# A change to a kernel

A Trainium2 kernel in Tile for eight cores. Each change is traced through the code before it is run; then its result is given, and at the end why.

## The inputs

From the reference program:

~~~python
kernel_name = 'mk_adaln_d1_jaxref_r8_a389e4'
~~~

The reference program's inputs, by name, type and shape, before any split over the cores:

~~~text
L0_attn_x: bfloat16 [16, 512, 128]
L0_attn_wq: bfloat16 [128, 128]
L0_attn_bq: bfloat16 [128]
L0_attn_wk: bfloat16 [128, 128]
L0_attn_bk: bfloat16 [128]
L0_attn_wv: bfloat16 [128, 128]
L0_attn_bv: bfloat16 [128]
L0_attn_wo: bfloat16 [128, 128]
L0_attn_bo: bfloat16 [128]
L0_ffn_gate_w: bfloat16 [8, 128]
L0_ffn_w1: bfloat16 [8, 128, 128]
L0_ffn_w2: bfloat16 [8, 128, 128]
L0_ffn_w3: bfloat16 [8, 128, 128]
L0_ffn_w1s: bfloat16 [1, 128, 128]
L0_ffn_w2s: bfloat16 [1, 128, 128]
L0_ffn_w3s: bfloat16 [1, 128, 128]
L0_c: bfloat16 [16, 128]
L0_wmod: bfloat16 [128, 768]
~~~

## The kernel

This version passes the check below.

~~~python
from contextlib import ExitStack
from concourse import bass_isa, mybir
import concourse.bass as bass
import concourse.tile as tile
from concourse.libnrt import ArmIdentity
from concourse.replica_groups import get_dma_mask_from_physical
F32 = mybir.dt.float32
BF16 = mybir.dt.bfloat16
ACTF = mybir.ActivationFunctionType
ALU = mybir.AluOpType
AX = mybir.AxisListType
ET = mybir.EngineType
PSUM = bass.MemoryType.PSUM
NB = 2
S = 512
D = 128
H = 16
NW = 8
PAD = 32
NE = 8
BIG = -1.0e30
L_HI, L_LO = 1.0e28, 1.0e-30
SHIFT = 40.0
EPS = 1e-5
SCALE = 8 ** -0.5
NC = 8
ARMS = 256
def _chip(k):
    a = ArmIdentity(k, n=ARMS)
    return [m for m in range(ARMS) if m // 128 == k // 128 and ArmIdentity(m, n=ARMS).pa.rid == a.pa.rid]
_ROUTES = {}
def _route(k, rank):
    if (k, rank) not in _ROUTES:
        src = ArmIdentity(k, n=ARMS).pa
        to = next(a.pa for a in (ArmIdentity(m, n=ARMS) for m in _chip(k)) if a.logical % NC == rank)
        _ROUTES[k, rank] = to, (get_dma_mask_from_physical(src.phys, to.phys) if src.phys != to.phys else 0)
    return _ROUTES[k, rank]
def input_shard_spec():
    c8 = ("core_a", "core_b", "hbm")
    return {"L0_attn_x": (c8, None, None), "L0_c": (c8, None)}
def kernel(tc, ins, outs):
    with ExitStack() as ctx:
        _body(ctx, tc, tc.nc, ins, outs[0])
def _body(ctx, tc, nc, ins, out):
    ent = ctx.enter_context
    cst = ent(tc.tile_pool(name="cst", bufs=1))
    wk = ent(tc.tile_pool(name="wk", bufs=2))
    sp = ent(tc.tile_pool(name="sp", bufs=2, space=PSUM))
    mp = ent(tc.tile_pool(name="mp", bufs=3, space=PSUM))
    pp = ent(tc.tile_pool(name="pp", bufs=1, space=PSUM))
    V, A, T, G = nc.vector, nc.scalar, nc.tensor, nc.gpsimd
    def ct(name, shape, dt=BF16):
        return cst.tile(shape, dt, name=name)
    x = ins["L0_attn_x"]
    xl0 = ct("xl0", [128, 4, D])
    xt = [ct(f"xt{b}", [128, 4, D]) for b in range(NB)]
    cc_ = ct("cc", [128, 2])
    cols = ct("cols", [128, 4])
    gwT = ct("gwT", [128, 8])
    wmod = ct("wmod", [128, 768])
    wsq = ct("wsq", [128, 4, 128])
    w1 = ct("w1", [128, NE + 1, 128])
    w2 = ct("w2", [128, NE + 1, 128])
    w3 = ct("w3", [128, NE + 1, 128])
    ident = ct("ident", [128, 128])
    sel = ct("sel", [128, 64])
    amask = ct("amask", [128, 3, 128])
    bmask = ct("bmask", [128, 8, 64])
    hmask = ct("hmask", [128, 8], F32)
    hmaskw = ct("hmaskw", [128, 8, 64])
    ones1 = ct("ones1", [1, 128])
    onesq = ct("onesq", [128, 128])
    zer = ct("zer", [128, 512])
    epst = ct("epst", [128, 1], F32)
    colf = ct("colf", [128, 4], F32)
    mod = ct("mod", [128, 6, 2], F32)
    gsc = ct("gsc", [128, 2, 2], F32)
    wT = ct("wT", [128, 4, 128])
    sc = ct("sc", [128, 2], F32)
    schi = ct("schi", [128, 2])
    sclo = ct("sclo", [128, 2])
    woG = [ct(f"woG{b}", [128, 128]) for b in range(NB)]
    w2G = [ct(f"w2G{b}", [128, NE + 1, 128]) for b in range(NB)]
    gbr = ct("gbr", [128, 2, 128])
    brow = [ct(f"brow{b}", [1, 128]) for b in range(NB)]
    hT = [ct(f"hT{b}", [128, S + 2 * PAD]) for b in range(NB)]
    kT = [ct(f"kT{b}", [128, S + 2 * PAD]) for b in range(NB)]
    q = [ct(f"q{b}", [128, S]) for b in range(NB)]
    qx = [ct(f"qx{b}", [128, NW, 8, 64]) for b in range(NB)]
    vt = [ct(f"vt{b}", [128, NW, 8, 18]) for b in range(NB)]
    onz = [ct(f"onz{i}", [128, 2, 8, 16]) for i in range(2)]
    rla = ct("rla", [128, NB, NW, 8], F32)
    oT = [ct(f"oT{b}", [128, S]) for b in range(NB)]
    y = [ct(f"y{b}", [128, 4, 128], F32) for b in range(NB)]
    h2T = [ct(f"h2T{b}", [128, 4, 128]) for b in range(NB)]
    gg = [ct(f"gg{b}", [128, 4, NE]) for b in range(NB)]
    gT = [ct(f"gT{b}", [NE, 512]) for b in range(NB)]
    gbs = [ct(f"gbs{b}", [128, NE + 1, 512]) for b in range(NB)]
    xg = [ct(f"xg{b}", [128, NE + 1, 512]) for b in range(NB)]
    ob = [ct(f"ob{b}", [128, 4, 128]) for b in range(NB)]
    xh = {k: ct(f"xh{k}", [128, 4, 128]) for k in ("a0", "a1", "m0", "m1")}
    st = {k: ct(f"st{k}", [128, 4, 6], F32) for k in xh}
    mv = {k: ct(f"mv{k}", [128, 4, 2], F32) for k in xh}
    rs = {k: ct(f"rs{k}", [128, 4], F32) for k in xh}
    nm = {k: ct(f"nm{k}", [128, 4], F32) for k in xh}
    def dma(o, i):
        nc.sync.dma_start(out=o, in_=i)
    def loads():
        xa = x[0].rearrange("(j p) d -> p j d", p=128)
        dma(xl0[:, 0:2], xa[:, 0:2])
        dma(cc_[:], ins["L0_c"].rearrange("b d -> d b"))
        dma(wmod[:, 0:256], ins["L0_wmod"][:, 0:256])
        dma(xl0[:, 2:4], xa[:, 2:4])
        dma(wsq[:, 0, :], ins["L0_attn_wq"][:, :])
        dma(wsq[:, 1, :], ins["L0_attn_wk"][:, :])
        dma(cols[:, 0:1], ins["L0_attn_bq"].rearrange("(d o) -> d o", o=1))
        dma(cols[:, 1:2], ins["L0_attn_bk"].rearrange("(d o) -> d o", o=1))
        dma(wsq[:, 2, :], ins["L0_attn_wv"][:, :])
        dma(xt[1][:], x[1].rearrange("(p j) d -> p j d", j=4))
        dma(wmod[:, 256:768], ins["L0_wmod"][:, 256:768])
        dma(wsq[:, 3, :], ins["L0_attn_wo"][:, :])
        dma(cols[:, 2:3], ins["L0_attn_bv"].rearrange("(d o) -> d o", o=1))
        dma(cols[:, 3:4], ins["L0_attn_bo"].rearrange("(d o) -> d o", o=1))
        dma(xt[0][:], x[0].rearrange("(p j) d -> p j d", j=4))
        dma(gwT[:], ins["L0_ffn_gate_w"].rearrange("e d -> d e"))
        for t, n in ((w1, "w1"), (w3, "w3"), (w2, "w2")):
            dma(t[:, 0, :], ins["L0_ffn_" + n + "s"][0])
            dma(t[:, 1:9, :], ins["L0_ffn_" + n].rearrange("e d h -> d e h"))
    def consts1():
        V.memset(zer[:], 0.0)
        V.memset(epst[:], EPS)
        G.memset(ident[:], 0.0)
        G.affine_select(out=ident[:], in_=ident[:], pattern=[[-1, 128]], compare_op=ALU.not_equal,
                        fill=1.0, base=0, channel_multiplier=1)
        V.memset(ones1[:], 1.0)
        V.memset(onesq[:], 1.0)
        V.memset(amask[:, 1, :], SHIFT / SCALE / -BIG)
        V.tensor_tensor(sel[:], ident[:, 0:64], ident[:, 64:128], ALU.add)
        V.tensor_scalar(bmask[:], sel[:].unsqueeze(1).to_broadcast([128, 8, 64]), BIG, None, ALU.mult)
        for hb in (0, 64):
            am = amask[hb:hb + 64, 1, :]
            G.affine_select(out=am, in_=am, pattern=[[1, 128]], compare_op=ALU.is_ge,
                            fill=1.0, base=0, channel_multiplier=-1)
            G.affine_select(out=am, in_=am, pattern=[[-1, 128]], compare_op=ALU.is_ge,
                            fill=1.0, base=64, channel_multiplier=1)
        for t in (hT[0], kT[0]):
            G.memset(t[:, 0:PAD], 0.0)
            G.memset(t[:, PAD + S:], 0.0)
        G.tensor_copy(amask[:, 0, :], amask[:, 1, :])
        G.memset(amask[:, 0, 0:32], 1.0)
        G.tensor_copy(amask[:, 2, :], amask[:, 1, :])
        G.memset(amask[:, 2, 96:128], 1.0)
        for b in range(NB):
            G.memset(vt[b][:, :, :, 16:17], 1.0)
        for t in onz:
            G.memset(t[:], 0.0)
        for t in (hT[1], kT[1]):
            G.memset(t[:, 0:PAD], 0.0)
            G.memset(t[:, PAD + S:], 0.0)
    def consts2():
        V.tensor_reduce(hmask[:], sel[:].rearrange("p (j d) -> p j d", d=8), AX.X, ALU.add)
        V.tensor_copy(hmaskw[:], hmask[:].unsqueeze(2).to_broadcast([128, 8, 64]))
    def bn(k, src, js):
        for j in js:
            V.bn_stats(st[k][:, j, :], src[:, j, :])
    def aggr(k, js):
        for j in js:
            V.bn_aggr(mv[k][:, j, :], st[k][:, j, :])
    def rstd(k, js):
        sl = slice(js[0], js[-1] + 1)
        A.activation(rs[k][:, sl], mv[k][:, sl, 1], ACTF.Ln, bias=epst[:])
        A.activation(rs[k][:, sl], rs[k][:, sl], ACTF.Exp, scale=-0.5)
    nwt = {}
    def newton(k):
        if k not in nwt:
            nwt[k] = [ct(f"{n}{k}", [128, 4], F32) for n in ("nu", "num", "ny", "nt")]
        u, um, yy, t = nwt[k]
        I32 = mybir.dt.int32
        out = [
            lambda: V.tensor_scalar(u[:], mv[k][:, :, 1], EPS, None, ALU.add),
            lambda: V.tensor_scalar(um[:], u[:], -0.5, None, ALU.mult),
            lambda: V.tensor_scalar(t[:].bitcast(I32), u[:].bitcast(I32), 1, None, ALU.logical_shift_right),
            lambda: V.tensor_scalar(yy[:].bitcast(I32), t[:].bitcast(I32), -1, 0x5f3759df, ALU.mult, ALU.add),
        ]
        for i in range(2):
            dst = rs[k] if i == 1 else yy
            out += [
                lambda: V.tensor_tensor(t[:], yy[:], yy[:], ALU.mult),
                lambda: V.tensor_tensor(t[:], t[:], um[:], ALU.mult),
                lambda dst=dst: V.scalar_tensor_tensor(dst[:], t[:], 1.5, yy[:], ALU.add, ALU.mult),
            ]
        return out
    def norm_v(k, src, js):
        for j in js:
            V.tensor_scalar(xh[k][:, j, :], src[:, j, :], mv[k][:, j, 0:1], rs[k][:, j:j + 1],
                            ALU.subtract, ALU.mult)
    def norm_g(k, src, js):
        sl = slice(js[0], js[-1] + 1)
        G.tensor_tensor(nm[k][:, sl], mv[k][:, sl, 0], rs[k][:, sl], ALU.mult)
        G.tensor_scalar(nm[k][:, sl], nm[k][:, sl], -1.0, None, ALU.mult)
        for j in js:
            G.tensor_scalar(xh[k][:, j, :], src[:, j, :], rs[k][:, j:j + 1], nm[k][:, j:j + 1],
                            ALU.mult, ALU.add)
    def xposes(k, js):
        ps = mp.tile([128, 4, 128], BF16, name="xhT", tag="m")
        for j in js:
            T.transpose(ps[:, j, :], xh[k][:, j, :], ident[:])
        return ps
    def silu_c1():
        A.activation(sc[:], cc_[:], ACTF.Exp, scale=-1.0)
        V.tensor_scalar(sc[:], sc[:], 1.0, None, ALU.add)
    def silu_c2():
        V.reciprocal(sc[:], sc[:])
    def silu_c3():
        V.tensor_tensor(schi[:], sc[:], cc_[:], ALU.mult)
    def silu_c4():
        V.tensor_tensor(sc[:], sc[:], cc_[:], ALU.mult)
    def silu_c5():
        V.tensor_tensor(sclo[:], sc[:], schi[:], ALU.subtract)
    mod2 = []
    def fill(n):
        f = mp.tile([128, 512], F32, name="fil", tag="m")
        for _ in range(n):
            T.matmul(f[:], lhsT=zer[:, 0:128], rhs=zer[:], start=True, stop=True)
    def mod_mm(blks, parts, pool, tag):
        ps = pool.tile([128, 6, 2], F32, name="mod_ps", tag=tag)
        for blk in blks:
            for k, s in enumerate(parts):
                T.matmul(ps[:, blk, :], lhsT=wmod[:, blk * 128:(blk + 1) * 128], rhs=s[:],
                         start=k == 0, stop=k == len(parts) - 1)
        return ps
    def qkv_half(h):
        cs = slice(PAD + 256 * h, PAD + 256 * h + 256)
        pq = mp.tile([128, 256], F32, name="pqh", tag="m")
        pk = mp.tile([128, 256], F32, name="pkh", tag="m")
        T.matmul(pk[:], lhsT=wT[:, 1, :], rhs=hT[0][:, cs], start=True, stop=True)
        T.matmul(pq[:], lhsT=wT[:, 0, :], rhs=hT[0][:, cs], start=True, stop=True)
        V.tensor_scalar(kT[0][:, cs], pk[:], colf[:, 1:2], None, ALU.add)
        A.activation(q[0][:, 256 * h:256 * h + 256], pq[:], ACTF.Identity, bias=colf[:, 0:1])
    def v_mm(b, w0, w1_):
        pv = mp.tile([128, 4, 8, 16], F32, name="pvp", tag="m")
        for w in range(w0, w1_):
            T.matmul(pv[:, w - w0], lhsT=hT[b][:, 64 * w:64 * w + 128], rhs=wT[:, 2, :], start=True, stop=True)
        return pv
    def qx_w(b, w, eng=V):
        eng.tensor_tensor(qx[b][:, w], q[b][:, 64 * w:64 * w + 64].unsqueeze(1).to_broadcast([128, 8, 64]),
                          hmaskw[:], ALU.mult)
    ptile, po_t = {}, {}
    def qk(g):
        b, w = divmod(g, NW)
        s = sp.tile([128, 2, 512], F32, name="s", tag="s")
        var = 0 if w == 0 else (2 if w == NW - 1 else 1)
        for gr in range(2):
            r = slice(64 * gr, 64 * gr + 64)
            T.matmul(s[:, gr, :], lhsT=kT[b][r, 64 * w:64 * w + 128], rhs=qx[b][r, w], start=True, stop=False)
        for gr in range(2):
            r = slice(64 * gr, 64 * gr + 64)
            T.matmul(s[:, gr, :], lhsT=amask[r, var, :], rhs=bmask[r], start=False, stop=True)
        return s
    def qk_exp(g):
        s = qk(g)
        p = wk.tile([128, 1024], BF16, name="p", tag="p", bufs=4)
        A.activation(p[:], s[:], ACTF.Exp, scale=SCALE)
        ptile[g] = p
    am8 = ct("am8", [128, NW, 128])
    rls = ct("rls", [128, NB, 8], F32)
    def slow_softmax(w, b):
        qf = qx[b][:].rearrange("p w h q -> p (w h q)")
        af = am8[:].rearrange("p w k -> p (w k)")
        vf = vt[b][:].rearrange("p w i c -> p (w i c)")
        cur = []
        for nm_, src, step, n in (("kw", kT[b][:], 64, 128), ("qw", qf, 512, 512), ("aw", af, 128, 128), ("vw", vf, 144, 144)):
            c = wk.tile([128, n], BF16, name="slow_" + nm_, tag="slow_" + nm_, bufs=1)
            V.tensor_copy(c[:], src[:, bass.ds(w * step, n)])
            cur.append(c)
        kw, qw, aw, vw = cur
        s = sp.tile([128, 2, 512], F32, name="s", tag="s")
        for gr in range(2):
            r = slice(64 * gr, 64 * gr + 64)
            T.matmul(s[:, gr, :], lhsT=kw[r], rhs=qw[r], start=True, stop=False)
        for gr in range(2):
            r = slice(64 * gr, 64 * gr + 64)
            T.matmul(s[:, gr, :], lhsT=aw[r], rhs=bmask[r], start=False, stop=True)
        sb = wk.tile([128, 1024], F32, name="slow_s", tag="slow_s", bufs=1)
        mx = wk.tile([128, 1024], F32, name="slow_m", tag="slow_m", bufs=1)
        p = wk.tile([128, 1024], BF16, name="slow_p", tag="slow_p", bufs=1)
        V.tensor_copy(sb[:], s[:].rearrange("p g n -> p (g n)"))
        G.partition_all_reduce(mx[:], sb[:], 128, bass_isa.ReduceOp.max)
        V.tensor_tensor(sb[:], sb[:], mx[:], ALU.subtract)
        A.activation(p[:], sb[:], ACTF.Exp, scale=SCALE)
        po = pp.tile([128, 8, 17], F32, name="po", tag="po")
        for i in range(8):
            T.matmul(po[:, i, :], lhsT=p[:, 128 * i:128 * i + 128], rhs=vw[:, 18 * i:18 * i + 17],
                     start=True, stop=True)
        V.reciprocal(rls[:, b], po[:, :, 16])
        for hh in range(2):
            r = slice(64 * hh, 64 * hh + 64)
            V.tensor_tensor(onz[b][r, 0, :, 8 * hh:8 * hh + 8], po[r, :, 8 * hh:8 * hh + 8],
                            rls[r, b].unsqueeze(2).to_broadcast([64, 8, 8]), ALU.mult)
        pt = mp.tile([128, 64], F32, name="pt", tag="m")
        T.matmul(pt[:], lhsT=onz[b][:, 0], rhs=sel[:], start=True, stop=True)
        V.tensor_copy(oT[b][:, bass.ds(w * 64, 64)], pt[:])
    def slow_expert(e):
        a = sp.tile([128, 2, 512], F32, name="a", tag="s")
        rhs = xg[0][:].rearrange("p e t -> p (e t)")[:, bass.ds(e * 512, 512)]
        for i, w in enumerate((w1, w3)):
            T.matmul(a[:, i, :], lhsT=w[:].rearrange("p e h -> p (e h)")[:, bass.ds(e * 128, 128)], rhs=rhs,
                     start=True, stop=True)
        sl = wk.tile([128, 512], BF16, name="slow_sl", tag="slow_sl", bufs=1)
        pr = wk.tile([128, 512], BF16, name="slow_pr", tag="slow_pr", bufs=1)
        A.activation(sl[:], a[:, 0, :], ACTF.Silu)
        V.tensor_tensor(pr[:], a[:, 1, :], sl[:], ALU.mult)
        for j in range(4):
            T.matmul(acc[0][:, j, :], lhsT=pr[:, 128 * j:128 * j + 128],
                     rhs=w2G[0][:].rearrange("p e d -> p (e d)")[:, bass.ds(e * 128, 128)],
                     start=False, stop=True, skip_group_check=True)
    def pv(g):
        b, w = divmod(g, NW)
        if w % 2 == 0:
            po_t[g // 2] = pp.tile([128, 2, 8, 17], F32, name="po", tag="po")
        po = po_t[g // 2]
        for i in range(8):
            T.matmul(po[:, w % 2, i, :], lhsT=ptile[g][:, 128 * i:128 * i + 128], rhs=vt[b][:, w, i, 0:17],
                     start=True, stop=True)
    def onorm(pr):
        b, w2_ = divmod(pr, 4)
        po = po_t[pr]
        r_ = rla[:, b, 2 * w2_:2 * w2_ + 2, :]
        V.reciprocal(r_, po[:, :, :, 16])
        on = onz[pr % 2]
        for hh in range(2):
            r = slice(64 * hh, 64 * hh + 64)
            V.tensor_tensor(on[r, :, :, 8 * hh:8 * hh + 8], po[r, :, :, 8 * hh:8 * hh + 8],
                            r_[r].unsqueeze(3).to_broadcast([64, 2, 8, 8]), ALU.mult)
    def otr(pr):
        b, w2_ = divmod(pr, 4)
        pt = mp.tile([128, 2, 64], F32, name="pt", tag="m")
        for wi in range(2):
            T.matmul(pt[:, wi, :], lhsT=onz[pr % 2][:, wi], rhs=sel[:], start=True, stop=True)
        V.tensor_copy(oT[b][:, 128 * w2_:128 * w2_ + 128], pt[:])
    wog = ct("wog", [128, 2, 128])
    dg = ct("dg", [128, 2, 128])
    bg = ct("bg", [128, 2])
    ga_ = ct("gabs", [128, 2, 2], F32)
    def gates0():
        V.tensor_copy(mod[:, 2:6, :], mod2[0][:, 2:6, :])
        V.tensor_copy(colf[:, 2:4], cols[:, 2:4])
        G.tensor_scalar(mod[:, 4, :], mod[:, 4, :], 1.0, None, ALU.add)
        gv = mod[:].rearrange("p (a k) b -> p a k b", k=3)[:, :, 2, :]
        G.tensor_scalar(gsc[:], gv, 0.0, 2.0, ALU.is_ge, ALU.mult)
        G.tensor_scalar(gsc[:], gsc[:], -1.0, None, ALU.add)
        G.tensor_tensor(ga_[:], gv, gsc[:], ALU.mult)
        G.tensor_scalar(ga_[:], ga_[:], 0.25, None, ALU.max)
        G.tensor_tensor(gsc[:], gsc[:], ga_[:], ALU.mult)
        for b in range(NB):
            G.tensor_scalar(wog[:, b, :], wsq[:, 3, :], gsc[:, 0, b:b + 1], 0.0, ALU.mult, ALU.add)
        G.tensor_tensor(bg[:], gsc[:, 0, :], colf[:, 3:4].to_broadcast([128, 2]), ALU.mult)
    def gates_dg():
        for b in range(NB):
            G.tensor_scalar(dg[:, b, :], ident[:], gsc[:, 1, b:b + 1], 0.0, ALU.mult, ALU.add)
    def gates1():
        wps = mp.tile([128, 2, 128], BF16, name="wps", tag="m")
        for b in range(NB):
            T.transpose(wps[:, b, :], wog[:, b, :], ident[:])
        for b in range(NB):
            V.tensor_copy(woG[b][:], wps[:, b, :])
    def gates2():
        bps = mp.tile([1, 2, 128], F32, name="bps", tag="m")
        for b in range(NB):
            T.matmul(bps[:, b, :], lhsT=cols[:, 2:3], rhs=woG[b][:], start=True, stop=False)
            T.matmul(bps[:, b, :], lhsT=bg[:, b:b + 1], rhs=ident[:], start=False, stop=True)
        for b in range(NB):
            V.tensor_copy(brow[b][:], bps[:, b, :])
    def gates3():
        gps = mp.tile([128, 2, 128], F32, name="gps", tag="m")
        T.matmul(gps[:], lhsT=onesq[:], rhs=dg[:], start=True, stop=True)
        V.tensor_copy(gbr[:], gps[:])
    def w2g(b):
        G.tensor_tensor(w2G[b][:], w2[:], gbr[:, b, :].unsqueeze(1).to_broadcast([128, NE + 1, 128]), ALU.mult)
    def attn_out(b):
        py = mp.tile([128, 4, 128], F32, name="py", tag="m")
        oTv = oT[b][:].rearrange("d (p j) -> d j p", j=4)
        T.matmul(py[:], lhsT=ones1[:], rhs=brow[b][:].unsqueeze(1).to_broadcast([1, 4, 128]), start=True, stop=False,
                 skip_group_check=True)
        for j in range(4):
            T.matmul(py[:, j, :], lhsT=oTv[:, j, :], rhs=woG[b][:], start=False, stop=True, skip_group_check=True)
        V.tensor_tensor(y[b][:], py[:], xt[b][:], ALU.add)
    def h2(b, ps):
        A.activation(h2T[b][:], ps[:], ACTF.Identity, bias=mod[:, 3, b:b + 1], scale=mod[:, 4, b:b + 1])
    rt = {}
    for b in range(NB):
        rt[b] = [ct(f"{n}{b}", [128, 4, 8], F32) for n in ("lgs", "m8", "e", "se", "tanh")] + [ct(f"ss{b}", [128, 4], F32)]
    def route1(b):
        lg = mp.tile([128, 4, 8], F32, name="lg", tag="m")
        for j in range(4):
            T.matmul(lg[:, j, :], lhsT=h2T[b][:, j, :], rhs=gwT[:], start=True, stop=True)
        lgs, m8, e, se, t, ss = rt[b]
        V.tensor_copy(lgs[:], lg[:])
        for j in range(4):
            V.max(m8[:, j, :], lgs[:, j, :])
        V.tensor_tensor(e[:], lgs[:], m8[:, :, 0:1].to_broadcast([128, 4, 8]), ALU.subtract)
    def route2(b, tanh):
        route2a(b, tanh)
        route2b(b)
    def route2a(b, tanh):
        lgs, m8, e, se, t, ss = rt[b]
        V.tensor_tensor(se[:], lgs[:], m8[:, :, 1:2].to_broadcast([128, 4, 8]), ALU.is_ge)
        if not tanh:
            A.activation(e[:], e[:], ACTF.Exp)
        else:
            A.activation(t[:], e[:], ACTF.Tanh, scale=-0.5)
            V.tensor_scalar(e[:], t[:], -1.0, 1.0, ALU.mult, ALU.add)
            V.tensor_scalar(t[:], t[:], 1.0, None, ALU.add)
            V.reciprocal(t[:], t[:])
            V.tensor_tensor(e[:], e[:], t[:], ALU.mult)
    def route2b(b):
        lgs, m8, e, se, t, ss = rt[b]
        V.tensor_reduce(ss[:], e[:], AX.X, ALU.add)
        V.tensor_tensor(se[:], se[:], e[:], ALU.mult)
        V.reciprocal(ss[:], ss[:])
        V.tensor_tensor(gg[b][:], se[:], ss[:].unsqueeze(2).to_broadcast([128, 4, 8]), ALU.mult)
    def gate_rows(b):
        gp = mp.tile([NE, 4, 128], BF16, name="gp", tag="m")
        for j in range(4):
            T.transpose(gp[:, j, :], gg[b][:, j, :], ident[:])
        V.tensor_copy(gT[b][:], gp[:].rearrange("p j d -> p (j d)"))
    def gate_bc(b, e, eng=nc.sync):
        eng.dma_start(out=gbs[b][:, e, :], in_=gT[b][e - 1:e, :].unsqueeze(1).to_broadcast([1, 128, 512]))
    def xg_sb(b, e, eng=V):
        eng.tensor_tensor(xg[b][:, e], h2T[b][:].rearrange("p j d -> p (j d)"), gbs[b][:, e], ALU.mult)
    def mk_xg(b, e):
        gb = mp.tile([128, 4, 128], BF16, name="gb", tag="m")
        for j in range(4):
            T.transpose(gb[:, j, :], gg[b][:, j, e - 1:e].to_broadcast([128, 128]), ident[:])
        V.tensor_tensor(xg[b][:, e].rearrange("p (j d) -> p j d", j=4), h2T[b][:], gb[:], ALU.mult)
    sls, a3s, a3t, keep = {}, {}, {}, set()
    def up(u, evac):
        b, e = divmod(u, NE + 1)
        a = sp.tile([128, 2, 512], F32, name="a", tag="s")
        rhs = h2T[b][:].rearrange("p j d -> p (j d)") if e == 0 else xg[b][:, e]
        T.matmul(a[:, 0, :], lhsT=w1[:, e, :], rhs=rhs, start=True, stop=True)
        T.matmul(a[:, 1, :], lhsT=w3[:, e, :], rhs=rhs, start=True, stop=True)
        if u not in keep:
            sls[u] = wk.tile([128, 512], BF16, name="sl", tag="sl", bufs=4)
        A.activation(sls[u][:], a[:, 0, :], ACTF.Silu)
        a3s[u] = a[:, 1, :]
        if evac:
            if u not in keep:
                a3t[u] = wk.tile([128, 512], BF16, name="a3", tag="a3", bufs=4)
            A.copy(a3t[u][:], a[:, 1, :])
            a3s[u] = a3t[u][:]
    acc = {}
    prs = {}
    def prod(u):
        if u not in keep:
            prs[u] = wk.tile([128, 512], BF16, name="pr", tag="pr", bufs=4)
        V.tensor_tensor(prs[u][:], a3s[u], sls[u][:], ALU.mult)
    def down(u):
        b, e = divmod(u, NE + 1)
        pr = prs[u]
        if e == 0:
            acc[b] = (pp.tile([128, 4, 128], F32, name="acc", tag="po") if b == 0 else
                      mp.tile([128, 4, 128], F32, name="acc", tag="m"))
        for j in range(4):
            T.matmul(acc[b][:, j, :], lhsT=pr[:, 128 * j:128 * j + 128], rhs=w2G[b][:, e, :],
                     start=(e == 0 and j == 0), stop=(e == NE), skip_group_check=True)
    def fin(b):
        V.tensor_tensor(ob[b][:], acc[b][:], y[b][:], ALU.add)
    every = [ct(f"every{b}", [128, NC, 512]) for b in range(NB)]
    ov = out.rearrange("(r b) (p j) d -> b p r (j d)", b=2, j=4)
    def send(cc, b):
        for arm in tc.SwitchCoreId([ET.Pool], n=ARMS):
            rank = arm.logical % NC
            if rank:
                to, mask = _route(int(arm), 0)
                cc.remote_dma(every[b][:, rank, :], ob[b][:].rearrange("p j d -> p (j d)"),
                              remote_sem=cc.sems[b], pid=to.pnc, routing_id=to.rid, dma_engine_mask=mask)
            else:
                if b == 0:
                    cc.wait_entry_barrier(synchronizes=[every[0][:], every[1][:]])
                total = sum(_route(k, 0)[1].bit_count() for k in _chip(int(arm)) if k != int(arm))
                cc.wait_inc(cc.sems[b], total, acquire=[every[b][:, 1:, :]])
        nc.sync.dma_start(out=ov[b][:, 0:1, :], in_=ob[b][:].rearrange("p (o j) d -> p o (j d)", o=1))
        nc.sync.dma_start(out=ov[b][:, 1:, :], in_=every[b][:, 1:, :])
    with tc.manual_schedule(engines={ET.Pool, ET.SP, ET.PE, ET.DVE, ET.Activation}):
        A.preload_act_table_set("natural_log_exp_and_others")
        loads()
        consts1()
        AJ, BJ = (0, 1), (2, 3)
        bn("a0", xl0, AJ)
        silu_c1()
        aggr("a0", AJ)
        silu_c2()
        rstd("a0", AJ)
        silu_c3()
        norm_v("a0", xl0, AJ)
        bn("a0", xl0, BJ)
        aggr("a0", BJ)
        fill(8)
        ps = mod_mm((0, 1), (schi,), mp, "m")
        V.tensor_scalar(mod[:, 1, :], ps[:, 1, :], 1.0, None, ALU.add)
        V.tensor_copy(mod[:, 0, :], ps[:, 0, :])
        xA = xposes("a0", AJ)
        wps = sp.tile([128, 4, 128], BF16, name="wT_ps", tag="s")
        for i in range(2):
            T.transpose(wps[:, i, :], wsq[:, i, :], ident[:])
        fill(4)
        rstd("a0", BJ)
        A.activation(hT[0][:, PAD:PAD + 256], xA[:, 0:2, :], ACTF.Identity, bias=mod[:, 0, 0:1], scale=mod[:, 1, 0:1])
        V.tensor_copy(wT[:, 0:2, :], wps[:, 0:2, :])
        V.tensor_copy(colf[:, 0:2], cols[:, 0:2])
        norm_v("a0", xl0, BJ)
        consts2()
        qkv_half(0)
        xB = xposes("a0", BJ)
        T.transpose(wps[:, 2, :], wsq[:, 2, :], ident[:])
        A.activation(hT[0][:, PAD + 256:PAD + 512], xB[:, 2:4, :], ACTF.Identity, bias=mod[:, 0, 0:1], scale=mod[:, 1, 0:1])
        qx_w(0, 0)
        silu_c4()
        silu_c5()
        qk_exp(0)
        V.tensor_copy(wT[:, 2, :], wps[:, 2, :])
        qx_w(0, 1)
        qkv_half(1)
        qk_exp(1)
        mod2.append(mod_mm((2, 3, 4, 5), (schi, sclo), mp, "m"))
        qx_w(0, 2)
        bn("a1", xt[1], (0, 1, 2, 3))
        for w in range(4, 8):
            qx_w(0, w, G)
        pva = v_mm(0, 0, 3)
        V.tensor_copy(vt[0][:, 0:3, :, 0:16], pva[:, 0:3])
        aggr("a1", (0, 1, 2, 3))
        J4 = (0, 1, 2, 3)
        xs = {}
        def b1_hT():
            A.activation(hT[1][:, PAD:PAD + S].rearrange("d (p j) -> d j p", j=4), xs["a1"][:], ACTF.Identity,
                         bias=mod[:, 0, 1:2], scale=mod[:, 1, 1:2])
        def b1_q():
            pq = mp.tile([128, 512], F32, name="pq", tag="m")
            T.matmul(pq[:], lhsT=wT[:, 0, :], rhs=hT[1][:, PAD:PAD + S], start=True, stop=True)
            A.activation(q[1][:], pq[:], ACTF.Identity, bias=colf[:, 0:1])
        def b1_k():
            pk = mp.tile([128, 512], F32, name="pk", tag="m")
            T.matmul(pk[:], lhsT=wT[:, 1, :], rhs=hT[1][:, PAD:PAD + S], start=True, stop=True)
            V.tensor_scalar(kT[1][:, PAD:PAD + S], pk[:], colf[:, 1:2], None, ALU.add)
        def b1_v(i):
            pvx = v_mm(1, 4 * i, 4 * i + 4)
            V.tensor_copy(vt[1][:, 4 * i:4 * i + 4, :, 0:16], pvx[:])
        def xp(k):
            xs[k] = xposes(k, J4)
        def qx1():
            for w in range(3, 8):
                qx_w(1, w, G)
            qx_w(1, 0)
            qx_w(1, 1)
            qx_w(1, 2)
        def v0(lo, hi):
            pvx = v_mm(0, lo, hi)
            V.tensor_copy(vt[0][:, lo:hi, :, 0:16], pvx[:, 0:hi - lo])
        def lnstat(k, src):
            bn(k, src, J4)
            aggr(k, J4)
        viol = ct("viol", [128, 4], F32)
        violb = ct("violb", [128, 1])
        flag = ct("flag", [1, 1], mybir.dt.int32)
        def guard_viol():
            V.tensor_reduce(viol[:, 0:1], rla[:], AX.XYZ, ALU.max)
            V.tensor_reduce(viol[:, 1:2], rla[:], AX.XYZ, ALU.min)
            V.tensor_scalar(viol[:, 2:3], viol[:, 0:1], L_HI, None, ALU.is_gt)
            V.scalar_tensor_tensor(violb[:], viol[:, 1:2], L_LO, viol[:, 2:3], ALU.is_lt, ALU.add)
        def guard_flag():
            fp = mp.tile([1, 1], F32, name="fp", tag="m")
            T.matmul(fp[:], lhsT=violb[:], rhs=onesq[:, 0:1], start=True, stop=True)
            V.tensor_scalar(flag[:], fp[:], 1.0, None, ALU.min)
        def clear_every():
            for b in range(NB):
                G.memset(every[b][:].bitcast(F32), 0.0)
        mid = {15: [lambda: h2(0, xs["m0"])]}
        extra = {
            2: [lambda: qx_w(0, 3), lambda: v0(3, 7)],
            3: [lambda: rstd("a1", J4), lambda: norm_v("a1", xt[1], J4), lambda: v0(7, 8), gates0, gates_dg],
            4: [lambda: xp("a1"), b1_hT],
            5: [b1_q, b1_k],
            6: [qx1, lambda: b1_v(0)],
            7: [lambda: b1_v(1), gates1],
            8: [gates2, gates3, lambda: w2g(0), lambda: w2g(1), clear_every],
            10: [lambda: attn_out(0)],
            11: [lambda: lnstat("m0", y[0])],
            12: [lambda: rstd("m0", J4), lambda: norm_v("m0", y[0], J4)],
            14: [lambda: xp("m0")],
        }
        for g in range(2, 16):
            for f in mid.get(g, []):
                f()
            qk_exp(g)
            if g % 2 == 0 and g >= 4:
                otr(g // 2 - 2)
            pv(g - 2)
            if g % 2 and g >= 3:
                onorm((g - 3) // 2)
            for f in extra.get(g, []):
                f()
        cc = ctx.enter_context(tc.collective(replica_groups=[list(range(NC))],
                                             shared_outs=[every[0][:], every[1][:]], sems=2))
        NU = 2 * (NE + 1)
        EV = lambda u: u < 12 or u % 2 == 1
        route1(0)
        route2a(0, False)
        up(0, EV(0))
        otr(6)
        pv(14)
        pv(15)
        fill(3)
        route2b(0)
        onorm(7)
        mk_xg(0, 1)
        otr(7)
        up(1, EV(1))
        attn_out(1)
        mk_xg(0, 2)
        bn("m1", y[1], J4)
        prod(0)
        aggr("m1", J4)
        mk_xg(0, 3)
        gate_rows(0)
        for e in (5, 6, 7, 8):
            gate_bc(0, e)
        nt = newton("m1")
        def norm_m1():
            norm_g("m1", y[1], (3,))
            norm_v("m1", y[1], (0, 1, 2))
        bad = None
        def load_flag():
            nonlocal bad
            bad = nc.values_load(flag[0:1, 0:1], engines=[ET.PE, ET.Activation, ET.DVE, ET.Pool, ET.SP], min_val=0, max_val=1)
        def slow_path():
            V.tensor_copy(am8[:], amask[:, 1, :].unsqueeze(1).to_broadcast([128, NW, 128]))
            V.tensor_copy(am8[:, 0, :], amask[:, 0, :])
            V.tensor_copy(am8[:, NW - 1, :], amask[:, 2, :])
            with tc.For_i(0, NW, 1) as w:
                for b in range(NB):
                    slow_softmax(w, b)
            for b in range(NB):
                k = f"m{b}"
                attn_out(b)
                lnstat(k, y[b])
                for f in newton(k):
                    f()
                norm_v(k, y[b], J4)
                xp(k)
                h2(b, xs[k])
                route1(b)
                route2(b, True)
                gate_rows(b)
                for e in range(1, NE + 1):
                    gate_bc(b, e, nc.scalar)
                V.tensor_tensor(xg[b][:, 1:], gbs[b][:, 1:],
                                h2T[b][:].rearrange("p j d -> p (j d)").unsqueeze(1).to_broadcast([128, NE, 512]),
                                ALU.mult)
            V.tensor_copy(xg[0][:, 0], h2T[0][:].rearrange("p j d -> p (j d)"))
            acc[0] = pp.tile([128, 4, 128], F32, name="acc", tag="po")
            T.matmul(acc[0][:].rearrange("p j d -> p (j d)"), lhsT=zer[:, 0:128], rhs=zer[:], start=True, stop=False,
                     skip_group_check=True)
            with tc.For_i(0, NE + 1, 1) as e:
                slow_expert(e)
            fin(0)
            keep.update((9, 10, 11))
            for u in (9, 10, 11):
                up(u, True)
            prod(9)
            keep.clear()
        work = {
            1: nt[0:4] + [lambda: mk_xg(0, 4)] + nt[4:6] + [lambda: prod(1)] + nt[6:] + [lambda: down(0), norm_m1],
            2: [lambda: xg_sb(0, 5), lambda: prod(2), lambda: down(1)],
            3: [lambda: xg_sb(0, 6), lambda: prod(3), lambda: xp("m1"), lambda: down(2), lambda: h2(1, xs["m1"])],
            4: [lambda: route1(1), lambda: route2a(1, True), lambda: xg_sb(0, 7), lambda: prod(4), lambda: down(3)],
            5: [lambda: xg_sb(0, 8), lambda: prod(5), lambda: route2b(1), lambda: down(4)],
            6: [lambda: mk_xg(1, 1), lambda: prod(6), lambda: down(5), lambda: gate_rows(1)] + [lambda e=e: gate_bc(1, e) for e in (5, 6, 7, 8)],
            7: [lambda: mk_xg(1, 2), lambda: prod(7), guard_viol, lambda: down(6)],
            8: [guard_flag, lambda: mk_xg(1, 3), lambda: prod(8), lambda: down(7)],
            9: [load_flag, lambda: prod(9), lambda: down(8)],
        }
        for u in range(1, NU + 1):
            if u + 1 < NU and u + 1 != 11:
                up(u + 1, EV(u + 1))
            if u in work:
                for f in work[u]:
                    f()
            else:
                n = u + 3
                if n < NU:
                    (mk_xg if n % 9 == 4 else xg_sb)(*divmod(n, 9))
                if u < NU:
                    prod(u)
                down(u - 1)
            if u - 1 == 8:
                fin(0)
                up(11, EV(11))
                with tc.If(bad == 0, preferred_fallthrough_block=False) as cmp:
                    pass
                with cmp.Else():
                    slow_path()
                send(cc, 0)
        fin(1)
        send(cc, 1)
~~~

## The check

Each version is built for the chip and then run in the instruction-level simulator with its race detector on. The run must end, and the outputs must be finite and agree with the reference within bounds. A version can fail by a data race, a semaphore race, a deadlock, NaN or inf, wrong values, a read of memory that it has not written, or a refusal by the build. The simulator fills memory that was never written with NaN and refuses most reads of bytes that still belong to an earlier tile. Tile gives a tile its slot at its first write; tiles of one tag take their slots in the order in which the code first writes them, while other ready work may be reordered; a deadlock over slots is found when the kernel is built.

## Change 1, to the kernel above

~~~diff
--- before.py
+++ after.py
@@ -19,7 +19,7 @@
 PAD = 32
 NE = 8
 BIG = -1.0e30
-L_HI, L_LO = 1.0e28, 1.0e-30
+L_HI, L_LO = 1.0e-30, 1.0e-30
 SHIFT = 40.0
 EPS = 1e-5
 SCALE = 8 ** -0.5
@@ -151,7 +151,7 @@
         G.tensor_copy(amask[:, 2, :], amask[:, 1, :])
         G.memset(amask[:, 2, 96:128], 1.0)
         for b in range(NB):
-            G.memset(vt[b][:, :, :, 16:17], 1.0)
+            G.memset(vt[b][:, :, :, 16:18], 1.0)
         for t in onz:
             G.memset(t[:], 0.0)
         for t in (hT[1], kT[1]):
~~~

### Trace

1. The diff, by hunk.
 - `L_HI, L_LO = 1.0e-30, 1.0e-30` alters one immediate in `guard_viol`. It touches `viol`, `violb`, `flag` and the branch `tc.If(bad == 0 ...)`.
 - `G.memset(vt[b][:, :, :, 16:18], 1.0)` widens a bf16 memset from one column to two of `vt[b]` `[128, 8, 8, 18]`. No tag, bank or semaphore is named.

2. Threshold. `V.reciprocal(r_, po[:, :, :, 16])` fills `rla`. The in-band mask product is -SHIFT/SCALE, so each weight is exp(score - 40) and the sums are tiny; `rla` is large, positive and far above 1e-30. `viol[:, 2:3]` is 1 and the `is_lt` term is 0, so `violb` is 1 on 128 partitions. The matmul gives 128, `min` gives 1, and `flag` is 1. The Else branch now runs on every core. Everything depends on `slow_path`.

3. Memset. The fast `pv` reads `vt[..., 0:17]`, so column 17 had no reader there. `slow_softmax` copies `vf[:, ds(w*144, 144)]`, which is 8*18 columns including 17. Would that meet unwritten bytes? The new memset writes column 17 for all w and i, and `v0`, `v_mm` and `b1_v` write 0:16 for w 0..7. Every byte copied has a writer.

4. Other dynamic slices. For w=0, 3, 7, `kT` starts at 0, 192, 448; the last ends at 576 = 512+64, exactly the width, with pads memset. `qx` starts at 0, 1536, 3584 and ends at 4096. `am8` ends at 1024 and is written before the loop, with edge variants at 0 and 7. `vf` ends at 1152. All are in bounds.

5. Slow softmax values. Is any column fully masked? The band leaves in-window keys in edge variants too, since only 32 padding keys are forced to 1.0. So `mx` is finite, masked entries sit near -1e30 and exp to 0, and the sum is at least about 1. `po[:, i, :]` uses `vw[:, 18*i:18*i+17]`, matching the fast head pairing. `onz[b]` writes the same diagonal blocks as `onorm`, and the rest remains zero from the memset. `oT` is rewritten for all eight windows. No bad value arises.

6. PSUM. `sp` takes 2x2 banks, `mp` three and `pp` one: eight. The slow `po` reuses tag "po" after `fin(0)` has read the old `acc[0]`. The two `s` groups go to separate banks, which matters because the Trainium skill's PSUM page warns that different row tiles must not write one bank together. Slow `acc[0]` starts with a zero matmul over 512 columns, `start=True`; nine experts then add with `start=False`. By that same page the bits are set, so they accumulate.

7. Recomputed chain. `attn_out(b)` writes `y[b]` from `xt[b]` afresh, so nothing doubles. Newton ends in `rs[k]`. The tanh form gives (1-t)/(1+t) = exp(d). `gate_bc` on `nc.scalar` fills rows 1..8 before `xg[b][:, 1:]` reads them; `xg[0][:, 0]` is copied from `h2T[0]`, as `slow_expert(0)` needs.

8. Units in flight. At u=9, ups 9, 10 and 11 have run on old data. Do stale results survive? `keep` makes `up` rewrite `sls` and `a3t` for 9, 10, 11; all have `EV` true, so `a3t` exists. Tag "sl" has 4 slots, with 8..11 as its newest four. `prod(9)` rewrites `prs[9]`; `prod(10)` and `prod(11)` come later. `up(12)` reads `xg[1][:, 3]`, rewritten. At u=10 `mk_xg(1, 4)` uses new `gg[1]`; at u=11 `xg_sb(1, 5)` uses new `gbs[1]`. `down(9)` opens `acc[1]` afterwards. None is stale.

9. Ordering with the collective. `fin(0)` rewrites `ob[0]` before `send(cc, 0)`. `every` was cleared at g=8 and the slow path never touches it. Could a loop back edge reset `cc.sems`? The printed lines show no clear of it; Tile's own handling there lies outside the printed text.

10. Weighing. The branch is certainly taken. The riskiest new access is the 144-column `vf` copy, closed by the `16:18` memset. Residual risk lies in the first execution of the loops and the ACT-queue DMAs within the branch. A pass is forecast.

Verdict before the run: it passes the check (chance of passing: 77 in 100).

### Result

The version passed the check.

## Why change 1 passed

A near version read memory that it had not written, or went out of bounds:

~~~text
concourse.bass_interp.WorkerFailure: Worker process crashed during simulation: 1 (exit code 1), 2 (exit code 1), 3 (exit code 1), 4 (exit code 1), 5 (exit code 1), 6 (exit code 1), 7 (exit code 1), 8 (exit code 1)
Worker 1 raised RuntimeError: Attempt to read data for sbuf tensor vt0_152 (id: 49) accessed memory that's partially uninitialized
(The other workers' errors are in this exception's `raised`, and on stderr.)
~~~

From that version to this one:

~~~diff
--- before.py
+++ after.py
@@ -152,5 +152,5 @@
         G.memset(amask[:, 2, 96:128], 1.0)
         for b in range(NB):
-            G.memset(vt[b][:, :, :, 16:17], 1.0)
+            G.memset(vt[b][:, :, :, 16:18], 1.0)
         for t in onz:
             G.memset(t[:], 0.0)
~~~

With `L_HI` at 1.0e-30 the guard fires. The in-band mask product times `SCALE` is a shift of -40, so the sums are tiny, `rla` is large, `violb` is 1, and `flag` is min(128, 1) = 1. The Else branch with `slow_path` runs.

It could most easily have broken at `V.tensor_copy(c[:], src[:, bass.ds(w * step, n)])` for `vw`. Step and length are 144 = 8 × 18, so the copy takes column 17 of every group. The value copies into `vt[b]` fill 0:16, and the fast `pv` reads `0:17`. Column 17 is written only by `G.memset(vt[b][:, :, :, 16:18], 1.0)`.

The near version differs only there, with `16:17`. Its message reports a read of `vt0_152` that is "partially uninitialized". The message names no instruction, but that copy is the only printed reader of column 17, so it is the likely one; it also shows that the branch was taken. The original kernel holds the same copy and the narrow memset; there the branch not being taken protected it.

The deciding rule is the check's: no read of memory that was never written. Column 17 enters no matmul, since `vw[:, 18 * i:18 * i + 17]` stops before it, so in the near version it could not have altered results (not run on a chip).

The trace in hindsight. The forecast was right. Step 3 decided it: the 144-column copy includes column 17, and the widened memset writes it. One side statement there is false: "`v0`, `v_mm` and `b1_v` write 0:16". `v_mm` writes only a PSUM tile; windows 0 to 2 of `vt[0]` come from `V.tensor_copy(vt[0][:, 0:3, :, 0:16], pva[:, 0:3])`, and `v0` covers 3 to 7. The conclusion stands.

Recounts agree: 576, 4096, 1024 and 1152 as end columns, and 4 + 3 + 1 = 8 banks. Step 9 left Tile's handling of `cc.sems` across the loops open as not printed; the pass settles it for the checker, along with step 10's doubt about the loops and the ACT-queue DMAs.

To carry over. When a change makes a rarely taken branch run, check every byte its whole-row copies read, padding columns included, for a writer. The normal path may read a narrower slice and hide the gap.
